# A change to a kernel

A Trainium2 kernel in Tile for eight cores. Each change is traced through the code before it is run; then its result is given, and at the end why.

## The inputs

From the reference program:

~~~python
kernel_name = 'mk_xattn_ffn_d1_seqx_r8_7d4d0a'
~~~

The reference program's inputs, by name, type and shape, before any split over the cores:

~~~text
x: bfloat16 [32, 128, 128]
ctx_1024: bfloat16 [32, 128, 128]
L0_xattn_W_qkv: bfloat16 [128, 3072]
L0_xattn_W_out: bfloat16 [1024, 128]
L0_xattn_b_out: bfloat16 [128]
L0_ffn_Wg: bfloat16 [16, 128]
L0_ffn_bg: bfloat16 [16]
L0_ffn_Wgu: bfloat16 [16, 128, 256]
L0_ffn_bgu: bfloat16 [16, 256]
L0_ffn_Wd: bfloat16 [16, 128, 128]
L0_ffn_bd: bfloat16 [16, 128]
~~~

## The kernel

This version passes the check below.

~~~python
import concourse.bass as bass
from concourse import mybir
F32 = mybir.dt.float32
BF = mybir.dt.bfloat16
FH = mybir.dt.float16
ACT = mybir.ActivationFunctionType
ALU = mybir.AluOpType
AX = mybir.AxisListType
B8 = ("core_a", "core_b", "hbm")
NB, NH, NE, T = 4, 16, 16, 512
def input_shard_spec():
    return {"x": (B8, None, None), "ctx_1024": (B8, None, None)}
def kernel(tc, ins, outs):
    nc = tc.nc
    x, ctx = ins["x"], ins["ctx_1024"]
    out = outs[0]
    with tc.sbuf_pool(name="const", bufs=1) as cp, tc.sbuf_pool(name="work", bufs=3) as wp, \
            tc.tile_pool(name="ps", bufs=1, space=bass.MemoryType.PSUM) as pp:
        def big():
            return pp.tile([128, 2, 512], F32, tag="big", name="big", bufs=2)
        def mid():
            return pp.tile([128, 2, 512], F32, tag="mid", name="mid", bufs=1)
        def small(dt=F32):
            return pp.tile([128, 512 if dt == F32 else 1024], dt, tag="small", name="small", bufs=1)
        x2p = pp.tile([128, NB, 128], F32, name="x2p")
        xt = cp.tile([128, NB, 128], BF, name="xt")
        ct = cp.tile([128, NB, 128], BF, name="ct")
        wqkv = cp.tile([128, 3072], BF, name="wqkv")
        wout = cp.tile([128, 8, 128], BF, name="wout")
        wgu = cp.tile([128, NE, 256], BF, name="wgu")
        wd = cp.tile([128, NE, 128], BF, name="wd")
        wg = cp.tile([16, 128], BF, name="wg")
        bgu = cp.tile([16, 256], BF, name="bgu")
        bd = cp.tile([16, 128], BF, name="bd")
        brow = cp.tile([1, 128 + 16], BF, name="brow")
        W = ins["L0_xattn_W_qkv"]
        nc.scalar.preload_act_table_set("natural_log_exp_and_others")
        nc.sync.dma_start(out=xt[:], in_=x[:, :, :].rearrange("b p d -> p b d"))
        nc.scalar.dma_start(out=ct[:], in_=ctx[:, :, :].rearrange("b p d -> p b d"))
        nc.sync.dma_start(out=wqkv[:, 0:1024], in_=W[:, 0:1024])
        nc.scalar.dma_start(out=wqkv[:, 1024:2048], in_=W[:, 1024:2048])
        nc.sync.dma_start(out=wqkv[:, 2048:3072], in_=W[:, 2048:3072])
        nc.sync.dma_start(out=wout[:], in_=ins["L0_xattn_W_out"][:, :].rearrange("(c p) d -> p c d", p=128))
        nc.sync.dma_start(out=wg[:], in_=ins["L0_ffn_Wg"][:, :])
        nc.sync.dma_start(out=bgu[:], in_=ins["L0_ffn_bgu"][:, :])
        nc.sync.dma_start(out=brow[:, 0:128], in_=ins["L0_xattn_b_out"][:].unsqueeze(0))
        nc.sync.dma_start(out=brow[:, 128:144], in_=ins["L0_ffn_bg"][:].unsqueeze(0))
        nc.sync.dma_start(out=bd[:], in_=ins["L0_ffn_bd"][:, :])
        nc.sync.dma_start(out=wgu[:], in_=ins["L0_ffn_Wgu"][:, :, :].rearrange("e h f -> h e f"))
        nc.sync.dma_start(out=wd[:], in_=ins["L0_ffn_Wd"][:, :, :].rearrange("e f h -> f e h"))
        idf = cp.tile([128, 128], F32, name="idf")
        idb = cp.tile([128, 128], BF, name="idb")
        idh = cp.tile([128, 128], FH, name="idh")
        ones = cp.tile([1, 128], BF, name="ones")
        epsr = cp.tile([128, 2], F32, name="epsr")
        v = cp.tile([128, NB, NH, 65], FH, name="v")
        sel = cp.tile([16, NE, 128], FH, name="sel")
        nc.vector.memset(epsr[:, 0:1], 1e-5)
        nc.vector.memset(epsr[:, 1:2], 11.914)
        nc.vector.memset(ones[:], 1.0)
        nc.gpsimd.memset(idf[:], 0.0)
        nc.gpsimd.affine_select(out=idf[:], in_=idf[:], pattern=[[-1, 128]], compare_op=ALU.not_equal,
                                fill=1.0, base=0, channel_multiplier=1)
        nc.vector.tensor_copy(idb[:], idf[:])
        nc.gpsimd.tensor_copy(idh[:], idf[:])
        nc.gpsimd.memset(v[:, :, :, 64:65], 1.0)
        nc.gpsimd.memset(sel[:], 0.0)
        nc.gpsimd.affine_select(out=sel[:], in_=sel[:], pattern=[[-1, NE], [0, 128]], compare_op=ALU.not_equal,
                                fill=1.0 / 1.702, base=0, channel_multiplier=1)
        rsall = cp.tile([128, 2, NB], F32, name="rsall")
        def layernorm(dst, src, bs, k):
            n = len(bs)
            st = wp.tile([128, NB, 6], F32, name="st")
            mv = wp.tile([128, NB, 2], F32, name="mv")
            lv = wp.tile([128, NB], F32, name="lv")
            for b in bs:
                nc.vector.bn_stats(out=st[:, b], in_=src[:, b])
            for b in bs:
                nc.vector.bn_aggr(out=mv[:, b], in_=st[:, b])
            s = slice(bs[0], bs[-1] + 1)
            nc.scalar.activation(lv[:, s], mv[:, s, 1], ACT.Ln, bias=epsr[:, 0:1])
            nc.scalar.activation(rsall[:, k, s], lv[:, s], ACT.Exp, scale=-0.5)
            for b in bs:
                nc.vector.tensor_scalar(out=dst[:, b], in0=src[:, b], scalar1=mv[:, b, 0:1], scalar2=rsall[:, k, b:b + 1],
                                        op0=ALU.subtract, op1=ALU.mult)
        xn = cp.tile([128, NB, 128], FH, name="xn")
        layernorm(xn, xt, [0, 1, 2, 3], 0)
        cT = cp.tile([128, T], BF, name="cT")
        xnT = cp.tile([128, T], FH, name="xnT")
        p = small(BF)
        for b in range(NB):
            nc.tensor.transpose(p[:, b * 128:(b + 1) * 128], ct[:, b], idb[:])
        nc.vector.tensor_copy(cT[:], p[:, 0:T])
        p = small(FH)
        for b in range(NB):
            nc.tensor.transpose(p[:, b * 128:(b + 1) * 128], xn[:, b], idh[:])
        nc.vector.tensor_copy(xnT[:], p[:, 0:T])
        qk = cp.tile([128, 8, 2, T], FH, name="qk")
        def proj_qk(j, eng):
            p = big()
            nc.tensor.matmul(p[:, 1], wqkv[:, 1024 + j * 128:1024 + (j + 1) * 128], cT[:], start=True, stop=True)
            nc.tensor.matmul(p[:, 0], wqkv[:, j * 128:(j + 1) * 128], xnT[:], start=True, stop=True)
            if eng:
                nc.scalar.copy(qk[:, j], p[:])
            else:
                nc.vector.tensor_copy(qk[:, j], p[:])
        def proj_v(b, eng):
            p = big()
            for i in range(2):
                nc.tensor.matmul(p[:, i], cT[:, b * 128:(b + 1) * 128], wqkv[:, 2048 + i * 512:2048 + (i + 1) * 512], start=True, stop=True)
            src = p[:].rearrange("p i (h d) -> p (i h) d", d=64)
            if eng:
                nc.scalar.copy(v[:, b, :, 0:64], src)
            else:
                nc.vector.tensor_copy(v[:, b, :, 0:64], src)
        rcall = cp.tile([128, NB, NH], F32, name="rcall")
        def attend(hf, b):
            bs = slice(b * 128, (b + 1) * 128)
            p = big()
            for i in range(8):
                r = slice((i % 2) * 64, (i % 2) * 64 + 64)
                j = hf * 4 + i // 2
                nc.tensor.matmul(p[:, i % 2, (i // 2) * 128:(i // 2 + 1) * 128], qk[r, j, 1, bs], qk[r, j, 0, bs], start=True, stop=True)
            e = wp.tile([128, 2, 4, 128], BF, name="e")
            nc.scalar.activation(e[:].rearrange("p a h q -> p a (h q)"), p[:], ACT.Exp, scale=0.125)
            po = mid()
            for i in range(8):
                h = hf * 8 + i
                nc.tensor.matmul(po[:, i // 4, (i % 4) * 65:(i % 4) * 65 + 65], e[:, i % 2, i // 2], v[:, b, h], start=True, stop=True)
            pv = po[:, :, 0:260].rearrange("p a (h d) -> p a h d", d=65)
            rc = rcall[:, b, hf * 8:hf * 8 + 8].rearrange("p (a h) -> p a h", a=2)
            nc.vector.reciprocal(rc, pv[:, :, :, 64])
            o = wp.tile([128, 2, 4, 64], FH, name="o")
            nc.vector.tensor_tensor(out=o[:], in0=pv[:, :, :, 0:64], in1=rc.unsqueeze(3).to_broadcast([128, 2, 4, 64]), op=ALU.mult)
            of = o[:].rearrange("p a h d -> p (a h d)")
            pt = small(FH)
            for j in range(4):
                nc.tensor.transpose(pt[:, j * 128:(j + 1) * 128], of[:, j * 128:(j + 1) * 128], idh[:])
            oT = wp.tile([128, 4, 128], FH, name="oT")
            nc.vector.tensor_copy(oT[:].rearrange("p j q -> p (j q)"), pt[:, 0:512])
            if hf == 0:
                nc.tensor.matmul(x2p[:, b], idb[:], xt[:, b], start=(b == 0), stop=False, skip_group_check=True)
                nc.tensor.matmul(x2p[:, b], ones[:], brow[:, 0:128], start=False, stop=False, skip_group_check=True)
            for j in range(4):
                nc.tensor.matmul(x2p[:, b], oT[:, j], wout[:, hf * 4 + j], start=False, stop=False, skip_group_check=True)
        for j in range(4):
            proj_qk(j, j % 2)
        for b in range(NB):
            proj_v(b, b % 2)
        for b in range(NB):
            attend(0, b)
            proj_qk(4 + b, 0)
        xn2 = cp.tile([128, NB, 128], FH, name="xn2")
        for b in range(NB):
            attend(1, b)
            layernorm(xn2, x2p, [b], 1)
        xn2T = cp.tile([128, T], FH, name="xn2T")
        p = small(FH)
        for b in range(NB):
            nc.tensor.transpose(p[:, b * 128:(b + 1) * 128], xn2[:, b], idh[:])
        nc.vector.tensor_copy(xn2T[:], p[:, 0:T])
        p = small(BF)
        nc.tensor.transpose(p[:, 0:16], wg[:], idb[0:16, 0:16])
        nc.tensor.transpose(p[:, 16:32], bgu[:, 0:256:2], idb[0:16, 0:16])
        nc.tensor.transpose(p[:, 32:48], bgu[:, 1:256:2], idb[0:16, 0:16])
        wgT = cp.tile([128, 16], BF, name="wgT")
        b7 = cp.tile([128, 16], F32, name="b7")
        bu1 = cp.tile([128, 16], F32, name="bu1")
        nc.vector.tensor_copy(wgT[:], p[:, 0:16])
        nc.vector.tensor_scalar(out=b7[:], in0=p[:, 16:32], scalar1=-1.0, scalar2=7.0, op0=ALU.mult, op1=ALU.add)
        nc.vector.tensor_scalar(out=bu1[:], in0=p[:, 32:48], scalar1=1.0, scalar2=None, op0=ALU.add)
        pl = small()
        plv = pl[:, 0:64].rearrange("p (b e) -> p b e", b=NB)
        for b in range(NB):
            nc.tensor.matmul(plv[:, b], xn2T[:, b * 128:(b + 1) * 128], wgT[:], start=True, stop=False)
            nc.tensor.matmul(plv[:, b], ones[:], brow[:, 128:144], start=False, stop=True)
        m8 = cp.tile([128, NB, 8], F32, name="m8")
        for b in range(NB):
            nc.vector.max(out=m8[:, b], in_=plv[:, b])
        lg = cp.tile([128, NB, 16], F32, name="lg")
        mk = cp.tile([128, NB, 16], F32, name="mk")
        s2 = cp.tile([128, NB], F32, name="s2")
        cw = cp.tile([128, NB, 16], FH, name="cw")
        nc.vector.tensor_tensor(out=lg[:], in0=plv, in1=m8[:, :, 0:1].to_broadcast([128, NB, 16]), op=ALU.subtract)
        nc.scalar.activation(lg[:], lg[:], ACT.Exp)
        nc.vector.tensor_tensor(out=mk[:], in0=plv, in1=m8[:, :, 1:2].to_broadcast([128, NB, 16]), op=ALU.is_ge)
        nc.vector.tensor_tensor(out=lg[:], in0=lg[:], in1=mk[:], op=ALU.mult)
        nc.vector.tensor_reduce(out=s2[:], in_=lg[:], axis=AX.X, op=ALU.add)
        nc.vector.reciprocal(s2[:], s2[:])
        nc.vector.tensor_tensor(out=cw[:], in0=lg[:], in1=s2[:].unsqueeze(2).to_broadcast([128, NB, 16]), op=ALU.mult)
        p = small(FH)
        for b in range(NB):
            nc.tensor.transpose(p[0:16, b * 128:(b + 1) * 128], cw[:, b], idh[:])
        cwT = cp.tile([16, T], FH, name="cwT")
        nc.vector.tensor_copy(cwT[:], p[0:16, 0:T])
        for b in range(NB):
            nc.tensor.matmul(x2p[:, b], cwT[:, b * 128:(b + 1) * 128], bd[:], start=False, stop=False, skip_group_check=True)
        x2f = x2p[:].rearrange("p b d -> p (b d)")
        pc = None
        for e in range(NE):
            pg = big()
            nc.tensor.matmul(pg[:, 0], wgu[:, e, 0:256:2], xn2T[:], start=True, stop=True)
            nc.tensor.matmul(pg[:, 1], wgu[:, e, 1:256:2], xn2T[:], start=True, stop=True)
            if e % 2 == 0:
                pc = mid()
                nc.tensor.matmul(pc[:, 0], sel[:, e], cwT[:], start=True, stop=True)
                nc.tensor.matmul(pc[:, 1], sel[:, e + 1], cwT[:], start=True, stop=True)
            r = wp.tile([128, T], F32, name="r")
            nc.scalar.activation(r[:], pg[:, 0], ACT.Relu, scale=-1.0, bias=b7[:, e:e + 1])
            s = wp.tile([128, T], BF, name="s")
            nc.scalar.activation(s[:], r[:], ACT.Silu, scale=-1.702, bias=epsr[:, 1:2])
            u = wp.tile([128, T], BF, name="u")
            nc.vector.tensor_scalar(out=u[:], in0=pg[:, 1], scalar1=bu1[:, e:e + 1], scalar2=8.0, op0=ALU.add, op1=ALU.min)
            uc = wp.tile([128, T], BF, name="uc")
            nc.vector.scalar_tensor_tensor(out=uc[:], in0=u[:], scalar=-6.0, in1=pc[:, e % 2], op0=ALU.max, op1=ALU.mult)
            h = wp.tile([128, T], BF, name="h")
            nc.gpsimd.tensor_tensor(out=h[:], in0=s[:], in1=uc[:], op=ALU.mult)
            for b in range(NB):
                nc.tensor.matmul(x2p[:, b], h[:, b * 128:(b + 1) * 128], wd[:, e], start=False, stop=(e == NE - 1),
                                 skip_group_check=True)
        mine = cp.tile([128, T], BF, name="mine")
        nc.vector.tensor_copy(mine[:], x2f)
        every = cp.tile([128, 8, T], BF, name="every")
        with tc.collective(replica_groups=[list(range(8))], shared_outs=[every[:]], sems=1) as cc:
            (recv,) = cc.sems
            cc.remote_dma_broadcast_einops(every[:], mine[:], remote_sem=recv, repeat="R p f -> S p R f")
            cc.wait_inc(recv, 16, acquire=[every[:]])
        for i in range(2):
            (nc.sync if i else nc.scalar).dma_start(out=out[i * 16:(i + 1) * 16].rearrange("rb p d -> p rb d"),
                                                   in_=every[:, i * 4:(i + 1) * 4].rearrange("p r (b d) -> p (r b) d", b=4))
~~~

## The check

Each version is built for the chip and then run in the instruction-level simulator with its race detector on. The run must end, and the outputs must be finite and agree with the reference within bounds. A version can fail by a data race, a semaphore race, a deadlock, NaN or inf, wrong values, a read of memory that it has not written, or a refusal by the build. The simulator fills memory that was never written with NaN and refuses most reads of bytes that still belong to an earlier tile. Tile gives a tile its slot at its first write; tiles of one tag take their slots in the order in which the code first writes them, while other ready work may be reordered; a deadlock over slots is found when the kernel is built.

## Change 1, to the kernel above

~~~diff
--- before.py
+++ after.py
@@ -1,230 +1,319 @@
 import concourse.bass as bass
 from concourse import mybir
+from concourse.dve_ops import TENSOR_ADD_SAT
 F32 = mybir.dt.float32
 BF = mybir.dt.bfloat16
 FH = mybir.dt.float16
 ACT = mybir.ActivationFunctionType
 ALU = mybir.AluOpType
 AX = mybir.AxisListType
+ENG = mybir.EngineType
 B8 = ("core_a", "core_b", "hbm")
 NB, NH, NE, T = 4, 16, 16, 512
+GMAX = 11.914 / (1.0 + 2.718281828459045 ** -11.914)
 def input_shard_spec():
     return {"x": (B8, None, None), "ctx_1024": (B8, None, None)}
 def kernel(tc, ins, outs):
     nc = tc.nc
     x, ctx = ins["x"], ins["ctx_1024"]
     out = outs[0]
+    V, S, P, G = nc.vector, nc.scalar, nc.tensor, nc.gpsimd
     with tc.sbuf_pool(name="const", bufs=1) as cp, tc.sbuf_pool(name="work", bufs=3) as wp, \
-            tc.tile_pool(name="ps", bufs=1, space=bass.MemoryType.PSUM) as pp:
-        def big():
-            return pp.tile([128, 2, 512], F32, tag="big", name="big", bufs=2)
-        def mid():
-            return pp.tile([128, 2, 512], F32, tag="mid", name="mid", bufs=1)
-        def small(dt=F32):
-            return pp.tile([128, 512 if dt == F32 else 1024], dt, tag="small", name="small", bufs=1)
+            tc.tile_pool(name="ps", bufs=1, space=bass.MemoryType.PSUM) as pp, \
+            tc.manual_schedule(engines={ENG.PE, ENG.Activation, ENG.DVE}):
+        def big(dt=F32):
+            return pp.tile([128, 2, 512 if dt == F32 else 1024], dt, tag="big", name="big", bufs=2)
         x2p = pp.tile([128, NB, 128], F32, name="x2p")
+        po = pp.tile([128, 2, 512], F32, name="po")
+        pt = pp.tile([128, 2, 512], FH, name="pt")
         xt = cp.tile([128, NB, 128], BF, name="xt")
         ct = cp.tile([128, NB, 128], BF, name="ct")
         wqkv = cp.tile([128, 3072], BF, name="wqkv")
         wout = cp.tile([128, 8, 128], BF, name="wout")
         wgu = cp.tile([128, NE, 256], BF, name="wgu")
         wd = cp.tile([128, NE, 128], BF, name="wd")
-        wg = cp.tile([16, 128], BF, name="wg")
-        bgu = cp.tile([16, 256], BF, name="bgu")
-        bd = cp.tile([16, 128], BF, name="bd")
-        brow = cp.tile([1, 128 + 16], BF, name="brow")
+        sm = cp.tile([16, 128 + 256], BF, name="sm")
+        bd = cp.tile([128, 128], BF, name="bd")
+        brow = cp.tile([128, 128 + 16], BF, name="brow")
         W = ins["L0_xattn_W_qkv"]
-        nc.scalar.preload_act_table_set("natural_log_exp_and_others")
+        S.preload_act_table_set("natural_log_exp_and_others")
+        idh = cp.tile([128, 128], FH, name="idh")
+        idb = cp.tile([128, 128], BF, name="idb")
+        one0 = cp.tile([128, 128], BF, name="one0")
+        epsr = cp.tile([128, 1], F32, name="epsr")
+        v = cp.tile([128, NB, NH, 65], FH, name="v")
+        sel = cp.tile([128, NE, 128], FH, name="sel")
+        cwT = cp.tile([128, T], FH, name="cwT")
+        wz = cp.tile([128, T], BF, name="wz")
+        V.memset(idh[:], 0.0)
+        V.memset(wz[:], 0.0)
+        V.memset(epsr[:], 1e-5)
+        V.memset(brow[:], 0.0)
+        V.memset(bd[:], 0.0)
+        V.memset(one0[:], 0.0)
+        V.memset(one0[0:1], 1.0)
         nc.sync.dma_start(out=xt[:], in_=x[:, :, :].rearrange("b p d -> p b d"))
-        nc.scalar.dma_start(out=ct[:], in_=ctx[:, :, :].rearrange("b p d -> p b d"))
+        S.dma_start(out=ct[:], in_=ctx[:, :, :].rearrange("b p d -> p b d"))
+        nc.sync.dma_start(out=wqkv[:, 1024:2048], in_=W[:, 1024:2048])
+        S.dma_start(out=wqkv[:, 2048:3072], in_=W[:, 2048:3072])
         nc.sync.dma_start(out=wqkv[:, 0:1024], in_=W[:, 0:1024])
-        nc.scalar.dma_start(out=wqkv[:, 1024:2048], in_=W[:, 1024:2048])
-        nc.sync.dma_start(out=wqkv[:, 2048:3072], in_=W[:, 2048:3072])
         nc.sync.dma_start(out=wout[:], in_=ins["L0_xattn_W_out"][:, :].rearrange("(c p) d -> p c d", p=128))
-        nc.sync.dma_start(out=wg[:], in_=ins["L0_ffn_Wg"][:, :])
-        nc.sync.dma_start(out=bgu[:], in_=ins["L0_ffn_bgu"][:, :])
-        nc.sync.dma_start(out=brow[:, 0:128], in_=ins["L0_xattn_b_out"][:].unsqueeze(0))
-        nc.sync.dma_start(out=brow[:, 128:144], in_=ins["L0_ffn_bg"][:].unsqueeze(0))
-        nc.sync.dma_start(out=bd[:], in_=ins["L0_ffn_bd"][:, :])
+        nc.sync.dma_start(out=sm[:, 0:128], in_=ins["L0_ffn_Wg"][:, :])
+        nc.sync.dma_start(out=sm[:, 128:384], in_=ins["L0_ffn_bgu"][:, :])
+        nc.sync.dma_start(out=brow[0:1, 0:128], in_=ins["L0_xattn_b_out"][:].unsqueeze(0))
+        nc.sync.dma_start(out=brow[0:1, 128:144], in_=ins["L0_ffn_bg"][:].unsqueeze(0))
+        nc.sync.dma_start(out=bd[0:16], in_=ins["L0_ffn_bd"][:, :])
         nc.sync.dma_start(out=wgu[:], in_=ins["L0_ffn_Wgu"][:, :, :].rearrange("e h f -> h e f"))
         nc.sync.dma_start(out=wd[:], in_=ins["L0_ffn_Wd"][:, :, :].rearrange("e f h -> f e h"))
-        idf = cp.tile([128, 128], F32, name="idf")
-        idb = cp.tile([128, 128], BF, name="idb")
-        idh = cp.tile([128, 128], FH, name="idh")
-        ones = cp.tile([1, 128], BF, name="ones")
-        epsr = cp.tile([128, 2], F32, name="epsr")
-        v = cp.tile([128, NB, NH, 65], FH, name="v")
-        sel = cp.tile([16, NE, 128], FH, name="sel")
-        nc.vector.memset(epsr[:, 0:1], 1e-5)
-        nc.vector.memset(epsr[:, 1:2], 11.914)
-        nc.vector.memset(ones[:], 1.0)
-        nc.gpsimd.memset(idf[:], 0.0)
-        nc.gpsimd.affine_select(out=idf[:], in_=idf[:], pattern=[[-1, 128]], compare_op=ALU.not_equal,
-                                fill=1.0, base=0, channel_multiplier=1)
-        nc.vector.tensor_copy(idb[:], idf[:])
-        nc.gpsimd.tensor_copy(idh[:], idf[:])
-        nc.gpsimd.memset(v[:, :, :, 64:65], 1.0)
-        nc.gpsimd.memset(sel[:], 0.0)
-        nc.gpsimd.affine_select(out=sel[:], in_=sel[:], pattern=[[-1, NE], [0, 128]], compare_op=ALU.not_equal,
-                                fill=1.0 / 1.702, base=0, channel_multiplier=1)
+        G.affine_select(out=idh[:], in_=idh[:], pattern=[[-1, 128]], compare_op=ALU.not_equal,
+                        fill=1.0, base=0, channel_multiplier=1)
+        V.tensor_copy(idb[:], idh[:])
+        G.memset(v[:, :, :, 64:65], 1.0)
+        G.memset(cwT[:], 0.0)
+        G.memset(sel[:], 0.0)
+        G.affine_select(out=sel[:], in_=sel[:], pattern=[[-1, NE], [0, 128]], compare_op=ALU.not_equal,
+                        fill=1.0 / 1.702, base=0, channel_multiplier=1)
+        optB = [e % 3 != 2 for e in range(NE)]
+        pw = big()
+        for i in range(9):
+            P.matmul(pw[:, i % 2], wz[:, 0:128], wz[:], start=True, stop=True)
         rsall = cp.tile([128, 2, NB], F32, name="rsall")
-        def layernorm(dst, src, bs, k):
-            n = len(bs)
+        mvall = cp.tile([128, 2, NB, 2], F32, name="mvall")
+        def ln_stats(src, bs, k):
             st = wp.tile([128, NB, 6], F32, name="st")
-            mv = wp.tile([128, NB, 2], F32, name="mv")
+            for b in bs:
+                V.bn_stats(out=st[:, b], in_=src[:, b])
+            for b in bs:
+                V.bn_aggr(out=mvall[:, k, b], in_=st[:, b])
+        def ln_rstd(bs, k):
+            s = slice(bs[0], bs[-1] + 1)
             lv = wp.tile([128, NB], F32, name="lv")
-            for b in bs:
-                nc.vector.bn_stats(out=st[:, b], in_=src[:, b])
-            for b in bs:
-                nc.vector.bn_aggr(out=mv[:, b], in_=st[:, b])
-            s = slice(bs[0], bs[-1] + 1)
-            nc.scalar.activation(lv[:, s], mv[:, s, 1], ACT.Ln, bias=epsr[:, 0:1])
-            nc.scalar.activation(rsall[:, k, s], lv[:, s], ACT.Exp, scale=-0.5)
-            for b in bs:
-                nc.vector.tensor_scalar(out=dst[:, b], in0=src[:, b], scalar1=mv[:, b, 0:1], scalar2=rsall[:, k, b:b + 1],
-                                        op0=ALU.subtract, op1=ALU.mult)
+            S.activation(lv[:, s], mvall[:, k, s, 1], ACT.Ln, bias=epsr[:])
+            S.activation(rsall[:, k, s], lv[:, s], ACT.Exp, scale=-0.5)
+        def ln_apply(dst, src, b, k, eng):
+            eng.tensor_scalar(out=dst[:, b], in0=src[:, b], scalar1=mvall[:, k, b, 0:1], scalar2=rsall[:, k, b:b + 1],
+                              op0=ALU.subtract, op1=ALU.mult)
         xn = cp.tile([128, NB, 128], FH, name="xn")
-        layernorm(xn, xt, [0, 1, 2, 3], 0)
         cT = cp.tile([128, T], BF, name="cT")
         xnT = cp.tile([128, T], FH, name="xnT")
-        p = small(BF)
-        for b in range(NB):
-            nc.tensor.transpose(p[:, b * 128:(b + 1) * 128], ct[:, b], idb[:])
-        nc.vector.tensor_copy(cT[:], p[:, 0:T])
-        p = small(FH)
-        for b in range(NB):
-            nc.tensor.transpose(p[:, b * 128:(b + 1) * 128], xn[:, b], idh[:])
-        nc.vector.tensor_copy(xnT[:], p[:, 0:T])
-        qk = cp.tile([128, 8, 2, T], FH, name="qk")
-        def proj_qk(j, eng):
+        kT = cp.tile([128, 8, T], FH, name="kT")
+        qT = cp.tile([128, 8, T], FH, name="qT")
+        def cp_to(eng, o, i):
+            if eng == "A":
+                S.copy(o, i)
+            else:
+                V.tensor_copy(o, i)
+        def proj(dst, base, rhs, j, eng):
             p = big()
-            nc.tensor.matmul(p[:, 1], wqkv[:, 1024 + j * 128:1024 + (j + 1) * 128], cT[:], start=True, stop=True)
-            nc.tensor.matmul(p[:, 0], wqkv[:, j * 128:(j + 1) * 128], xnT[:], start=True, stop=True)
-            if eng:
-                nc.scalar.copy(qk[:, j], p[:])
+            for i in range(2):
+                P.matmul(p[:, i], wqkv[:, base + (j + i) * 128:base + (j + i + 1) * 128], rhs[:], start=True, stop=True)
+            if len(eng) == 1:
+                cp_to(eng, dst[:, j:j + 2], p[:])
             else:
-                nc.vector.tensor_copy(qk[:, j], p[:])
+                for i in range(2):
+                    cp_to(eng[i], dst[:, j + i], p[:, i])
         def proj_v(b, eng):
             p = big()
             for i in range(2):
-                nc.tensor.matmul(p[:, i], cT[:, b * 128:(b + 1) * 128], wqkv[:, 2048 + i * 512:2048 + (i + 1) * 512], start=True, stop=True)
-            src = p[:].rearrange("p i (h d) -> p (i h) d", d=64)
-            if eng:
-                nc.scalar.copy(v[:, b, :, 0:64], src)
+                P.matmul(p[:, i], cT[:, b * 128:(b + 1) * 128], wqkv[:, 2048 + i * 512:2048 + (i + 1) * 512], start=True, stop=True)
+            if len(eng) == 1:
+                cp_to(eng, v[:, b, :, 0:64], p[:].rearrange("p i (h d) -> p (i h) d", d=64))
             else:
-                nc.vector.tensor_copy(v[:, b, :, 0:64], src)
+                for i in range(2):
+                    cp_to(eng[i], v[:, b, i * 8:i * 8 + 8, 0:64], p[:, i].rearrange("p (h d) -> p h d", d=64))
+        ln_stats(xt, [0, 1], 0)
+        ln_rstd([0, 1], 0)
+        ln_stats(xt, [2, 3], 0)
+        ln_rstd([2, 3], 0)
+        p = big(BF)
+        for b in range(NB):
+            P.transpose(p[:, 0, b * 128:(b + 1) * 128], ct[:, b], idb[:])
+        S.copy(cT[:], p[:, 0, 0:T])
+        ln_apply(xn, xt, 0, 0, V)
+        ln_apply(xn, xt, 1, 0, V)
+        ln_apply(xn, xt, 2, 0, G)
+        ln_apply(xn, xt, 3, 0, V)
+        proj(kT, 1024, cT, 0, "A")
+        p = big(FH)
+        for b in range(NB):
+            P.transpose(p[:, 0, b * 128:(b + 1) * 128], xn[:, b], idh[:])
+        V.tensor_copy(xnT[:], p[:, 0, 0:T])
+        proj(kT, 1024, cT, 2, "AV")
+        proj(qT, 0, xnT, 0, "VA")
+        proj(qT, 0, xnT, 2, "AV")
         rcall = cp.tile([128, NB, NH], F32, name="rcall")
-        def attend(hf, b):
+        pd, et, ot, oTt = {}, {}, {}, {}
+        pov = po[:, :, 0:260].rearrange("p a (h d) -> p a h d", d=65)
+        def rcv(n):
+            return rcall[:, n % 4, (n // 4) * 8:(n // 4) * 8 + 8].rearrange("p (a h) -> p a h", a=2)
+        def dots(n):
+            hf, b = divmod(n, 4)
             bs = slice(b * 128, (b + 1) * 128)
-            p = big()
+            pd[n] = big()
             for i in range(8):
                 r = slice((i % 2) * 64, (i % 2) * 64 + 64)
                 j = hf * 4 + i // 2
-                nc.tensor.matmul(p[:, i % 2, (i // 2) * 128:(i // 2 + 1) * 128], qk[r, j, 1, bs], qk[r, j, 0, bs], start=True, stop=True)
-            e = wp.tile([128, 2, 4, 128], BF, name="e")
-            nc.scalar.activation(e[:].rearrange("p a h q -> p a (h q)"), p[:], ACT.Exp, scale=0.125)
-            po = mid()
+                P.matmul(pd[n][:, i % 2, (i // 2) * 128:(i // 2 + 1) * 128], kT[r, j, bs], qT[r, j, bs], start=True, stop=True)
+        def expo(n):
+            et[n] = wp.tile([128, 2, 4, 128], BF, name="e")
+            S.activation(et[n][:].rearrange("p a h q -> p a (h q)"), pd[n][:], ACT.Exp, scale=0.125)
+        def av(n):
+            hf, b = divmod(n, 4)
             for i in range(8):
-                h = hf * 8 + i
-                nc.tensor.matmul(po[:, i // 4, (i % 4) * 65:(i % 4) * 65 + 65], e[:, i % 2, i // 2], v[:, b, h], start=True, stop=True)
-            pv = po[:, :, 0:260].rearrange("p a (h d) -> p a h d", d=65)
-            rc = rcall[:, b, hf * 8:hf * 8 + 8].rearrange("p (a h) -> p a h", a=2)
-            nc.vector.reciprocal(rc, pv[:, :, :, 64])
-            o = wp.tile([128, 2, 4, 64], FH, name="o")
-            nc.vector.tensor_tensor(out=o[:], in0=pv[:, :, :, 0:64], in1=rc.unsqueeze(3).to_broadcast([128, 2, 4, 64]), op=ALU.mult)
-            of = o[:].rearrange("p a h d -> p (a h d)")
-            pt = small(FH)
+                P.matmul(po[:, i // 4, (i % 4) * 65:(i % 4) * 65 + 65], et[n][:, i % 2, i // 2], v[:, b, hf * 8 + i], start=True, stop=True)
+        def rec(n):
+            V.reciprocal(rcv(n), pov[:, :, :, 64])
+        def norm(n):
+            ot[n] = wp.tile([128, 2, 4, 64], FH, name="o")
+            V.tensor_tensor(out=ot[n][:], in0=pov[:, :, :, 0:64], in1=rcv(n).unsqueeze(3).to_broadcast([128, 2, 4, 64]), op=ALU.mult)
+        def tr(n):
+            of = ot[n][:].rearrange("p a h d -> p (a h d)")
             for j in range(4):
-                nc.tensor.transpose(pt[:, j * 128:(j + 1) * 128], of[:, j * 128:(j + 1) * 128], idh[:])
-            oT = wp.tile([128, 4, 128], FH, name="oT")
-            nc.vector.tensor_copy(oT[:].rearrange("p j q -> p (j q)"), pt[:, 0:512])
-            if hf == 0:
-                nc.tensor.matmul(x2p[:, b], idb[:], xt[:, b], start=(b == 0), stop=False, skip_group_check=True)
-                nc.tensor.matmul(x2p[:, b], ones[:], brow[:, 0:128], start=False, stop=False, skip_group_check=True)
+                P.transpose(pt[:, n % 2, j * 128:(j + 1) * 128], of[:, j * 128:(j + 1) * 128], idh[:])
+        def oev(n, eng):
+            oTt[n] = wp.tile([128, 4, 128], FH, name="oT")
+            cp_to(eng, oTt[n][:].rearrange("p j q -> p (j q)"), pt[:, n % 2])
+        def outp(n):
+            hf, b = divmod(n, 4)
             for j in range(4):
-                nc.tensor.matmul(x2p[:, b], oT[:, j], wout[:, hf * 4 + j], start=False, stop=False, skip_group_check=True)
-        for j in range(4):
-            proj_qk(j, j % 2)
-        for b in range(NB):
-            proj_v(b, b % 2)
-        for b in range(NB):
-            attend(0, b)
-            proj_qk(4 + b, 0)
+                P.matmul(x2p[:, b], oTt[n][:, j], wout[:, hf * 4 + j], start=False, stop=False, skip_group_check=True)
         xn2 = cp.tile([128, NB, 128], FH, name="xn2")
-        for b in range(NB):
-            attend(1, b)
-            layernorm(xn2, x2p, [b], 1)
         xn2T = cp.tile([128, T], FH, name="xn2T")
-        p = small(FH)
-        for b in range(NB):
-            nc.tensor.transpose(p[:, b * 128:(b + 1) * 128], xn2[:, b], idh[:])
-        nc.vector.tensor_copy(xn2T[:], p[:, 0:T])
-        p = small(BF)
-        nc.tensor.transpose(p[:, 0:16], wg[:], idb[0:16, 0:16])
-        nc.tensor.transpose(p[:, 16:32], bgu[:, 0:256:2], idb[0:16, 0:16])
-        nc.tensor.transpose(p[:, 32:48], bgu[:, 1:256:2], idb[0:16, 0:16])
         wgT = cp.tile([128, 16], BF, name="wgT")
+        bs17 = cp.tile([128, 16], F32, name="bs17")
         b7 = cp.tile([128, 16], F32, name="b7")
         bu1 = cp.tile([128, 16], F32, name="bu1")
-        nc.vector.tensor_copy(wgT[:], p[:, 0:16])
-        nc.vector.tensor_scalar(out=b7[:], in0=p[:, 16:32], scalar1=-1.0, scalar2=7.0, op0=ALU.mult, op1=ALU.add)
-        nc.vector.tensor_scalar(out=bu1[:], in0=p[:, 32:48], scalar1=1.0, scalar2=None, op0=ALU.add)
-        pl = small()
-        plv = pl[:, 0:64].rearrange("p (b e) -> p b e", b=NB)
-        for b in range(NB):
-            nc.tensor.matmul(plv[:, b], xn2T[:, b * 128:(b + 1) * 128], wgT[:], start=True, stop=False)
-            nc.tensor.matmul(plv[:, b], ones[:], brow[:, 128:144], start=False, stop=True)
         m8 = cp.tile([128, NB, 8], F32, name="m8")
-        for b in range(NB):
-            nc.vector.max(out=m8[:, b], in_=plv[:, b])
+        mid = cp.tile([128, NB], F32, name="mid")
         lg = cp.tile([128, NB, 16], F32, name="lg")
         mk = cp.tile([128, NB, 16], F32, name="mk")
-        s2 = cp.tile([128, NB], F32, name="s2")
         cw = cp.tile([128, NB, 16], FH, name="cw")
-        nc.vector.tensor_tensor(out=lg[:], in0=plv, in1=m8[:, :, 0:1].to_broadcast([128, NB, 16]), op=ALU.subtract)
-        nc.scalar.activation(lg[:], lg[:], ACT.Exp)
-        nc.vector.tensor_tensor(out=mk[:], in0=plv, in1=m8[:, :, 1:2].to_broadcast([128, NB, 16]), op=ALU.is_ge)
-        nc.vector.tensor_tensor(out=lg[:], in0=lg[:], in1=mk[:], op=ALU.mult)
-        nc.vector.tensor_reduce(out=s2[:], in_=lg[:], axis=AX.X, op=ALU.add)
-        nc.vector.reciprocal(s2[:], s2[:])
-        nc.vector.tensor_tensor(out=cw[:], in0=lg[:], in1=s2[:].unsqueeze(2).to_broadcast([128, NB, 16]), op=ALU.mult)
-        p = small(FH)
+        plv = po[:, 0, 448:512].rearrange("p (b e) -> p b e", b=NB)
+        def prep():
+            pb = big(BF)
+            P.transpose(pb[:, 0, 0:16], sm[:, 0:128], idb[0:16, 0:16])
+            P.transpose(pb[:, 0, 16:32], sm[:, 128:384:2], idb[0:16, 0:16])
+            P.transpose(pb[:, 0, 32:48], sm[:, 129:384:2], idb[0:16, 0:16])
+            V.tensor_copy(wgT[:], pb[:, 0, 0:16])
+            V.tensor_scalar(out=bs17[:], in0=pb[:, 0, 16:32], scalar1=1.702, scalar2=None, op0=ALU.mult)
+            V.tensor_scalar(out=b7[:], in0=pb[:, 0, 32:48], scalar1=-1.0, scalar2=7.0, op0=ALU.mult, op1=ALU.add)
+            V.tensor_scalar(out=bu1[:], in0=pb[:, 0, 32:48], scalar1=1.0, scalar2=None, op0=ALU.add)
+        def x2init():
+            for b in range(NB):
+                P.matmul(x2p[:, b], idb[:], xt[:, b], start=(b == 0), stop=False, skip_group_check=True)
+                P.matmul(x2p[:, b], one0[:], brow[:, 0:128], start=False, stop=False, skip_group_check=True)
+        def xn2tr(b):
+            P.transpose(pt[:, b % 2, 0:128], xn2[:, b], idh[:])
+        def xn2ev(b):
+            V.tensor_copy(xn2T[:, b * 128:(b + 1) * 128], pt[:, b % 2, 0:128])
+        def logits(b):
+            P.matmul(plv[:, b], xn2T[:, b * 128:(b + 1) * 128], wgT[:], start=True, stop=False)
+            P.matmul(plv[:, b], one0[:], brow[:, 128:144], start=False, stop=True)
+        def route(b):
+            V.max(out=m8[:, b], in_=plv[:, b])
+            V.tensor_tensor(out=mid[:, b:b + 1], in0=m8[:, b, 0:1], in1=m8[:, b, 1:2], op=ALU.add)
+            V.tensor_scalar(out=mk[:, b], in0=plv[:, b], scalar1=m8[:, b, 1:2], scalar2=0.5, op0=ALU.is_ge, op1=ALU.mult)
+            V.tensor_scalar(out=lg[:, b], in0=plv[:, b], scalar1=2.0, scalar2=mid[:, b:b + 1], op0=ALU.mult, op1=ALU.subtract)
+        extra = {-2: [("v", 0, "VA")], -1: [("v", 1, "AV")], 0: [("v", 2, "AV"), ("k", 4, "VA")],
+                 1: [("v", 3, "VA"), ("q", 4, "AV")], 2: [("k", 6, "VA"), ("q", 6, "AV")]}
+        for n in range(-2, 8):
+            if 4 <= n - 1:
+                outp(n - 1)
+                ln_stats(x2p, [n - 5], 1)
+            elif 0 <= n - 1:
+                outp(n - 1)
+            if n + 2 < 8:
+                dots(n + 2)
+                expo(n + 2)
+            if 4 <= n - 1:
+                ln_rstd([n - 5], 1)
+            for kind, j, eng in extra.get(n, []):
+                if kind == "v":
+                    proj_v(j, eng)
+                elif kind == "k":
+                    proj(kT, 1024, cT, j, eng)
+                else:
+                    proj(qT, 0, xnT, j, eng)
+            if 0 <= n + 1 < 8:
+                av(n + 1)
+                rec(n + 1)
+            if 0 <= n:
+                tr(n)
+                oev(n, "V" if n < 4 else "A")
+            if 0 <= n + 1 < 8:
+                norm(n + 1)
+            if n == 0:
+                x2init()
+                prep()
+            if 4 <= n - 1:
+                ln_apply(xn2, x2p, n - 5, 1, V)
+                xn2tr(n - 5)
+                xn2ev(n - 5)
+                logits(n - 5)
+                route(n - 5)
+        outp(7)
+        ln_stats(x2p, [3], 1)
+        ln_rstd([3], 1)
+        ln_apply(xn2, x2p, 3, 1, V)
+        S.preload_act_table_set("silu_and_others")
+        xn2tr(3)
+        xn2ev(3)
+        logits(3)
+        pgs, pcs, ht = {}, {}, {}
+        def gu(e):
+            pgs[e] = big()
+            P.matmul(pgs[e][:, 0], wgu[:, e, 0:256:2], xn2T[:], start=True, stop=True)
+            P.matmul(pgs[e][:, 1], wgu[:, e, 1:256:2], xn2T[:], start=True, stop=True)
+        gu(0)
+        gu(1)
+        route(3)
+        th = cp.tile([128, NB, 16], F32, name="th")
+        S.activation(th[:], lg[:], ACT.Tanh, scale=0.5)
+        V.scalar_tensor_tensor(out=cw[:], in0=th[:], scalar=1.0, in1=mk[:], op0=ALU.add, op1=ALU.mult)
         for b in range(NB):
-            nc.tensor.transpose(p[0:16, b * 128:(b + 1) * 128], cw[:, b], idh[:])
-        cwT = cp.tile([16, T], FH, name="cwT")
-        nc.vector.tensor_copy(cwT[:], p[0:16, 0:T])
+            P.transpose(pt[0:16, 0, b * 128:(b + 1) * 128], cw[:, b], idh[:])
+        V.tensor_copy(cwT[0:16], pt[0:16, 0])
+        def selmm(e):
+            P.matmul(po[:, e % 2], sel[:, e], cwT[:], start=True, stop=True)
+        def down(e):
+            for b in range(NB):
+                P.matmul(x2p[:, b], ht[e][:, b * 128:(b + 1) * 128], wd[:, e], start=False, stop=(e == NE - 1),
+                         skip_group_check=True)
+        selmm(0)
         for b in range(NB):
-            nc.tensor.matmul(x2p[:, b], cwT[:, b * 128:(b + 1) * 128], bd[:], start=False, stop=False, skip_group_check=True)
+            P.matmul(x2p[:, b], cwT[:, b * 128:(b + 1) * 128], bd[:], start=False, stop=False, skip_group_check=True)
+        selmm(1)
+        for e in range(NE):
+            pg = pgs[e]
+            s = wp.tile([128, T], BF, name="s")
+            S.activation(s[:], pg[:, 0], ACT.Silu, scale=1.702, bias=bs17[:, e:e + 1])
+            u = wp.tile([128, T], BF, name="u")
+            if optB[e]:
+                r = wp.tile([128, T], FH, name="r")
+                S.activation(r[:], pg[:, 1], ACT.Relu, scale=-1.0, bias=b7[:, e:e + 1])
+                V.tensor_scalar(out=r[:], in0=r[:], scalar1=8.0, scalar2=6.0, op0=ALU.subtract, op1=ALU.min)
+                V.tensor_scalar(out=u[:], in0=r[:], scalar1=-1.0, scalar2=None, op0=ALU.mult)
+            else:
+                V.custom_op(TENSOR_ADD_SAT, out=u[:], in0=pg[:, 1], in1=bu1[:, e:e + 1].to_broadcast([128, T]), s0=8.0, s1=-6.0)
+            sc = wp.tile([128, T], BF, name="sc")
+            V.scalar_tensor_tensor(out=sc[:], in0=s[:], scalar=GMAX, in1=po[:, e % 2], op0=ALU.min, op1=ALU.mult)
+            ht[e] = wp.tile([128, T], BF, name="h")
+            G.tensor_tensor(out=ht[e][:], in0=sc[:], in1=u[:], op=ALU.mult)
+            if e + 2 < NE:
+                gu(e + 2)
+                selmm(e + 2)
+            if e >= 1:
+                down(e - 1)
+        down(NE - 1)
+        mine = cp.tile([128, T], BF, name="mine")
         x2f = x2p[:].rearrange("p b d -> p (b d)")
-        pc = None
-        for e in range(NE):
-            pg = big()
-            nc.tensor.matmul(pg[:, 0], wgu[:, e, 0:256:2], xn2T[:], start=True, stop=True)
-            nc.tensor.matmul(pg[:, 1], wgu[:, e, 1:256:2], xn2T[:], start=True, stop=True)
-            if e % 2 == 0:
-                pc = mid()
-                nc.tensor.matmul(pc[:, 0], sel[:, e], cwT[:], start=True, stop=True)
-                nc.tensor.matmul(pc[:, 1], sel[:, e + 1], cwT[:], start=True, stop=True)
-            r = wp.tile([128, T], F32, name="r")
-            nc.scalar.activation(r[:], pg[:, 0], ACT.Relu, scale=-1.0, bias=b7[:, e:e + 1])
-            s = wp.tile([128, T], BF, name="s")
-            nc.scalar.activation(s[:], r[:], ACT.Silu, scale=-1.702, bias=epsr[:, 1:2])
-            u = wp.tile([128, T], BF, name="u")
-            nc.vector.tensor_scalar(out=u[:], in0=pg[:, 1], scalar1=bu1[:, e:e + 1], scalar2=8.0, op0=ALU.add, op1=ALU.min)
-            uc = wp.tile([128, T], BF, name="uc")
-            nc.vector.scalar_tensor_tensor(out=uc[:], in0=u[:], scalar=-6.0, in1=pc[:, e % 2], op0=ALU.max, op1=ALU.mult)
-            h = wp.tile([128, T], BF, name="h")
-            nc.gpsimd.tensor_tensor(out=h[:], in0=s[:], in1=uc[:], op=ALU.mult)
-            for b in range(NB):
-                nc.tensor.matmul(x2p[:, b], h[:, b * 128:(b + 1) * 128], wd[:, e], start=False, stop=(e == NE - 1),
-                                 skip_group_check=True)
-        mine = cp.tile([128, T], BF, name="mine")
-        nc.vector.tensor_copy(mine[:], x2f)
+        V.tensor_copy(mine[:, 0:256], x2f[:, 0:256])
+        S.copy(mine[:, 256:512], x2f[:, 256:512])
         every = cp.tile([128, 8, T], BF, name="every")
         with tc.collective(replica_groups=[list(range(8))], shared_outs=[every[:]], sems=1) as cc:
             (recv,) = cc.sems
             cc.remote_dma_broadcast_einops(every[:], mine[:], remote_sem=recv, repeat="R p f -> S p R f")
             cc.wait_inc(recv, 16, acquire=[every[:]])
         for i in range(2):
-            (nc.sync if i else nc.scalar).dma_start(out=out[i * 16:(i + 1) * 16].rearrange("rb p d -> p rb d"),
-                                                   in_=every[:, i * 4:(i + 1) * 4].rearrange("p r (b d) -> p (r b) d", b=4))
+            (nc.sync if i else S).dma_start(out=out[i * 16:(i + 1) * 16].rearrange("rb p d -> p rb d"),
+                                            in_=every[:, i * 4:(i + 1) * 4].rearrange("p r (b d) -> p (r b) d", b=4))
~~~

### Trace

1. The hunks, in order.
   - Header: imports `TENSOR_ADD_SAT`, adds `ENG`, `GMAX` and engine aliases.
   - Pools: `manual_schedule` covers PE, Activation and DVE. Tags `mid` and `small` go; `po` (2 banks) and `pt` (1 bank) become fixed tiles.
   - Constants: `wg`/`bgu` merge into `sm`. `bd`, `brow`, `one0`, `sel` and `cwT` grow to 128 partitions with zero fill. Loads are reordered and nine warm-up matmuls on `wz` are added.
   - Layernorm: split into `ln_stats`, `ln_rstd` and `ln_apply`, with `mvall` shared.
   - Projections: `qk` becomes `kT` and `qT`, each [128, 8, 512]; `proj` writes two j per call.
   - Attention: `attend` is split into `dots`, `expo`, `av`, `rec`, `norm`, `tr`, `oev`, `outp`, software-pipelined over n = -2..7, with a table `extra` of late projections.
   - Routing: logits go to `po[:, 0, 448:512]`; a tanh replaces the exponent sum.
   - FFN: experts prefetch two ahead; the gate/up algebra changes.
   - Tail: `mine` is copied out by two engines.

2. PSUM space. `big` is [128, 2, 512] F32, 4 KiB, 2 banks, two slots: 4 banks. `x2p` is 2 KiB: 1 bank. `po` is 4 KiB: 2 banks. `pt` is 2 x 512 x 2 bytes = 2 KiB: 1 bank. The total is 8, which the Trainium skill's PSUM page gives as the number of banks. `big(BF)` is 2 x 1024 x 2 = 4 KiB, the same slot. This closes.

3. Zero-filled constants. `V.memset(brow[:], 0.0)` precedes the DMA into `brow[0:1, ...]`, and `V.memset(bd[:], 0.0)` precedes `bd[0:16]`. `one0` has row 0 at 1.0 and the rest at 0, so `one0` against `brow` adds row 0 only. `cwT` is cleared by `G.memset` before `V.tensor_copy(cwT[0:16], ...)`. `sel` rows 16 to 127 stay 0, since the select fills where p equals e, with e below 16. All 128 rows are written before the matmuls that read them.

4. Slots of `big` under the fixed order. Could a third `big` be written before the first has had its last read in program order? `pw` has no reader. Each `proj`, `proj_v` and `prep` evacuates its own tile at once, and `expo(n + 2)` follows `dots(n + 2)`. In the FFN, both reads of `pgs[e]` precede `gu(e + 2)`. No slot cycle is formed.

5. `po` sharing. `av` writes columns 0 to 259 of each bank; logits write 448 to 511 of bank 0. The page states that a start clears bits over the whole bank, not data. Each `av` output is a single matmul, and the two matmuls of `logits(b)` are adjacent on PE. A later `av` start therefore cannot cut a logits sum in half, and the earlier logits data stays. `selmm(0)` overwrites bank 0 after `route(3)` in program order, so the overlap on `plv` orders it.

6. `x2p`. `x2init` runs at n = 0 and the first `outp(0)` at n = 1. The only `start=True` is for b = 0, so the other columns find clear bits and overwrite once, then add. This closes.

7. Pipeline operands, first the values. `v[:, 0]` is projected at n = -2 and `av(0)` runs at n = -1. `v[:, 1]` comes at n = -1 and `av(1)` at n = 0. `v[:, 2]` comes at n = 0 and `av(2)` at n = 1. `v[:, 3]` comes at n = 1 and `av(3)` at n = 2. All are early enough. `av(4)` onward reuses these blocks.

8. Keys and queries. Before the loop, `proj(kT, 1024, cT, 0, ...)` and `(…, 2, …)` write `kT[:, 0:4]`; the two `qT` calls write `qT[:, 0:4]`. `dots(0)` to `dots(3)` have hf = 0 and j = 0..3, so trips n = -2 to 1 are served.
   At n = 2 the code calls `dots(4)`. `divmod(4, 4)` gives hf = 1, b = 0, and `j = hf * 4 + i // 2` for i = 0..7 gives j = 4, 4, 5, 5, 6, 6, 7, 7. Are all four pairs written by then?
   - `extra[0]` holds `("k", 4, "VA")`, writing `kT[:, 4]` and `kT[:, 5]`.
   - `extra[1]` holds `("q", 4, "AV")`, writing `qT[:, 4]` and `qT[:, 5]`.
   - `extra[2]` holds `("k", 6, "VA"), ("q", 6, "AV")`, writing index 6 and 7 of both.
   
   Inside one trip, `dots(n + 2)` and `expo(n + 2)` stand above `for kind, j, eng in extra.get(n, []):`. At n = 2 the matmuls i = 4..7 of `dots(4)` therefore read `kT[r, 6, 0:128]`, `qT[r, 6, 0:128]` and index 7 before the projections that write them.

9. Could anything else supply those bytes? No memset touches `kT` or `qT`, and no other call has base index 6. Could the scheduler move the projection ahead? Tile's dependencies follow the traced order: the read precedes the write, so the write waits for the read. PE is also in `manual_schedule`. The read is early on every schedule. `kT` and `qT` are single tiles of a `bufs=1` pool with their own names, so the bytes are fresh and hold the NaN fill.

10. What follows from it. The products fill columns 256 to 511 of both banks of `pd[4]`, `expo(4)` passes them on, and `av(4)` carries them to `po`, then `outp(4)` to `x2p[:, 0]`. `dots(5)` at n = 3 comes after both projections and is right. The damage is one block of 128 queries, heads 12 to 15.

11. Remaining places. Routing: `lg` = 2l - (m1 + m2), and 0.5 (1 + tanh(lg / 2)) is the sigmoid of m1 - m2 for the winner, which equals a two-way softmax. Relu path: max(7 - up - b, 0) - 8, min 6, negated, is up + b + 1 clamped to [-6, 8]. Gate: `GMAX` is silu(11.914), matching a clamp of the gate at 7. `ht[e]` is read one trip later, within three buffers. The body of `TENSOR_ADD_SAT` is not printed, and the verdict does not rest on it.

12. Weighing. The certain fault is in `dots(4)`: four head pairs' worth of `kT` and `qT`, indices 6 and 7, are read one statement group before they are first written. No race or slot cycle comes before it. The NaN it would spread is the consequence; the first event is the read of never-written bytes. The forecast is a failure by an unwritten read, with a non-finite value as the alternative name for the same fault.

Verdict before the run: it reads memory that it has not written, or goes out of bounds (chance of passing: 3 in 100).

### Result

The version read memory that it had not written, or went out of bounds.

~~~text
concourse.bass_interp.WorkerFailure: Worker process crashed during simulation: 1 (exit code 1), 2 (exit code 1), 3 (exit code 1), 4 (exit code 1), 5 (exit code 1), 6 (exit code 1), 7 (exit code 1), 8 (exit code 1)
Worker 1 raised RuntimeError: Attempt to read data for sbuf tensor kT_171 (id: 28) accessed memory that's uninitialized
(The other workers' errors are in this exception's `raised`, and on stderr.)
~~~

## Trying a fix

Step 8 found this fault. `kT_171` is `kT`, and the uninitialized bytes are its indices 6 and 7, read by `dots(4)`. The repair must place both base-6 projections, `qT` included, in trips before n = 2; changing the table keeps the `dots`/`expo` lookahead intact.

~~~diff
--- before.py
+++ after.py
@@ -215,6 +215,6 @@
             V.tensor_scalar(out=mk[:, b], in0=plv[:, b], scalar1=m8[:, b, 1:2], scalar2=0.5, op0=ALU.is_ge, op1=ALU.mult)
             V.tensor_scalar(out=lg[:, b], in0=plv[:, b], scalar1=2.0, scalar2=mid[:, b:b + 1], op0=ALU.mult, op1=ALU.subtract)
-        extra = {-2: [("v", 0, "VA")], -1: [("v", 1, "AV")], 0: [("v", 2, "AV"), ("k", 4, "VA")],
-                 1: [("v", 3, "VA"), ("q", 4, "AV")], 2: [("k", 6, "VA"), ("q", 6, "AV")]}
+        extra = {-2: [("v", 0, "VA")], -1: [("v", 1, "AV")], 0: [("v", 2, "AV"), ("k", 4, "VA"), ("k", 6, "VA")],
+                 1: [("v", 3, "VA"), ("q", 4, "AV"), ("q", 6, "AV")]}
         for n in range(-2, 8):
             if 4 <= n - 1:
~~~

All eight indices of `kT` and `qT` are now written by the end of trip n = 1, before `dots(4)`. Each added `proj` evacuates its `big` tile at once, so two slots still suffice and the PSUM total stays at 8 banks. The remaining risk is a second fault behind the first, chiefly in `TENSOR_ADD_SAT`, whose body is not printed, or in the tanh routing. It weighs little. Chance of passing: 84 in 100.

The patched version passed the check.

The pass confirms that `dots(4)` lacked its base-6 projections and that the check finds no second fault behind that one; the patched version was not run on a chip. The patch cures the fault, since real projections now supply the operands. It gives up the projections of trip 2 and puts three in each of trips 0 and 1. Putting the `extra` loop above `dots(n + 2)` would also order the writes first, so the try's "must place both base-6 projections, `qT` included, in trips before n = 2" is stricter than the rule: trip 2 itself would do, above `dots(4)`.

## Why change 1 failed

The deciding rule comes from the check's statement on unwritten memory and from the code's order: an earlier read is not made to wait for a later write. Before the change, the loop over `attend(0, b)` and `proj_qk(4 + b, 0)` finished every late projection before the first `attend(1, b)`.

A chip would be harmed (not run): by the code, its matmuls would multiply whatever SBUF held at those addresses for heads 12 to 15 of block 0.

The trace in hindsight. The forecast was right. Step 8 decided it, by listing the indices of `dots(4)` against the trip in which `extra` writes each. The count in step 12, "four head pairs' worth of `kT` and `qT`", holds only if the two tensors are counted apart: indices 6 and 7 hold two heads each, so the heads affected are the four of step 10, 12 to 15. Step 11 left the body of `TENSOR_ADD_SAT` open as not printed. The patched version still uses it and passed the check, so that doubt closes for the simulator. The NaN consequence in step 12 was not seen, since the unwritten read stopped the workers first.

To carry over. When work is moved into a software-pipelined loop with a table of late producers, list for each trip the indices its consumers read, and check that their producers are issued in an earlier trip or above the consumer within the same trip.
